# A change to a kernel

A Trainium2 kernel in Tile. Each change is traced through the code before it is run; then its result is given, and at the end why.

## The inputs

From the reference program:

~~~python
kernel_name = 'mk_conv_seq_d4_conv_nhwc128_d1afa3'
~~~

The reference program's inputs, by name, type and shape:

~~~text
x: float32 [4, 64, 64, 128]
L0_conv_qkv_w: float32 [128, 384]
L0_conv_qkv_b: float32 [384]
L0_conv_proj_w: float32 [128, 128]
L0_conv_proj_b: float32 [128]
L0_conv_rpb: float32 [4, 13, 13]
L0_conv_g1_w: float32 [128, 64]
L0_conv_g1_b: float32 [64]
L0_conv_g2_w: float32 [64, 1]
L0_conv_g2_b: float32 [1]
L1_conv_gn_scale: float32 [128]
L1_conv_gn_bias: float32 [128]
L1_conv_wq: float32 [128, 128]
L1_conv_bq: float32 [128]
L1_conv_wk: float32 [128, 128]
L1_conv_bk: float32 [128]
L1_conv_wv: float32 [128, 128]
L1_conv_bv: float32 [128]
L1_conv_wo: float32 [128, 128]
L1_conv_bo: float32 [128]
L2_conv_W_left: float32 [128, 128]
L2_conv_b_left: float32 [128]
L2_conv_W_right: float32 [128, 128]
L2_conv_b_right: float32 [128]
L2_conv_W_gate: float32 [128, 128]
L2_conv_b_gate: float32 [128]
L2_conv_W_eq: float32 [128, 128]
L2_conv_b_eq: float32 [128]
L2_conv_W_out: float32 [128, 128]
L2_conv_b_out: float32 [128]
L2_conv_ln_scale: float32 [128]
L2_conv_ln_bias: float32 [128]
L3_conv_Win: float32 [128, 512]
L3_conv_conv_w: float32 [256, 1, 3, 3]
L3_conv_conv_b: float32 [256]
L3_conv_Wxproj: float32 [256, 10]
L3_conv_dt_weight: float32 [4, 256, 8]
L3_conv_A_log: float32 [1024, 1]
L3_conv_D_param: float32 [1024]
L3_conv_dt_bias: float32 [1024]
L3_conv_gamma: float32 [256]
L3_conv_beta: float32 [256]
L3_conv_Wout: float32 [256, 128]
~~~

## The kernel

This version passes the check below. Parts that the changes do not touch are left out, as marked.

~~~python
from contextlib import ExitStack
import concourse.bass as bass
import concourse.tile as tile
from concourse import mybir
from concourse.masks import make_identity
from concourse._compat import with_exitstack
F32 = mybir.dt.float32
AF = mybir.ActivationFunctionType
ALU = mybir.AluOpType
AX = mybir.AxisListType
PSUM = bass.MemoryType.PSUM
DRAM = bass.MemoryType.DRAM
P = 128
B, H, W, C = 4, 64, 64, 128
L = H * W
NT = L // P
BR, BC = 8, 16
CH = 512
NCH = L // CH
HEADS, HD, KS = 4, 32, 7
NEG = -1.0e30
GH = 64
DI = 256
RANK = 8
NDBL = RANK + 2
MA = {}
MB = {}
COL = {}
ROW = {}
def _layout(into, parts):
    at = 0
    for name, n in parts:
        into[name] = (at, at + n)
        at += n
    return at
NMA = _layout(MA, [("qkv", 384), ("proj", 128), ("g1", GH), ("wq", 128), ("wk", 128), ("right", 128), ("gate", 128),
                   ("out", 128), ("group", 128), ("wv", 128), ("wo", 128), ("left", 128), ("eq", 128), ("cmask", 64)])
NMB = _layout(MB, [("win", 512), ("wout", 256), ("wx", 2 * NDBL)])
NCOL = _layout(COL, [("bq0", 1), ("bk0", 1), ("g1b", 1), ("g2w", 1), ("gn_s", 1), ("gn_b", 1), ("bq", 1), ("bk", 1),
                     ("b_left", 1), ("b_right", 1), ("b_gate", 1), ("b_eq", 1), ("ln_s", 1), ("ln_b", 1),
                     ("conv_b", 2), ("a_log", 8), ("d", 8), ("dt_b", 8), ("gamma", 2), ("beta", 2)])
NROW = _layout(ROW, [("bv0", 128), ("proj_b", 128), ("b_out", 128), ("g2b", 1), ("bv", 128), ("bo", 128)])
RC = CH // W
SC = 2 * CH
class Early:
    pass
def region(n, dy, dx):
    return max(0, -dy - RC * n), min(RC, H - dy - RC * n), max(0, -dx), min(W, W - dx)
@with_exitstack
def conv_seq(ctx, tc, x, mata, matb, cols, rows, rpb, dtw, convw, sel, out):
    nc = tc.nc
    xf = x.rearrange("b h w c -> b (h w) c")
    of = out.rearrange("b h w c -> b (h w) c")
    dram = ctx.enter_context(tc.tile_pool(name="dram", bufs=1, space=DRAM))
    const = ctx.enter_context(tc.tile_pool(name="const", bufs=1))
    x3_d = [dram.tile([P, L], F32, name=f"x3_d{b}") for b in range(B)]
    def stored(name):
        return [[dram.tile([P, L], F32, name=f"{name}{b}_{f}") for f in range(2)] for b in range(B)]
    ub_d, zf_d = stored("ub_d"), stored("zf_d")
    dbl_d = [dram.tile([NDBL, L], F32, name=f"dbl_d{b}") for b in range(B)]
    ct_d = [dram.tile([1, L], F32, name=f"ct_d{b}") for b in range(B)]
    gw_d, bw_d = dram.tile([P, 2, C], F32, name="gw_d"), dram.tile([P, C], F32, name="bw_d")
    y_d = [
        [
            [[dram.tile([P, SC], F32, name=f"y{t}_{b}{f}{n}") for n in range(L // SC)] for f in range(2)]
# ... lines 66 to 69 left out
    ident = const.tile([P, P], F32, name="ident")
    make_identity(nc, ident)
    col = const.tile([P, NCOL], F32, name="col")
    nc.sync.dma_start(col, cols)
    def cl(name, i=0, n=1, p=P):
        a = COL[name][0] + i
        return col[0:p, a:a + n]
    dt = const.tile([P, DI], F32, name="dt")
    nc.sync.dma_start(dt, dtw)
    na = const.tile([P, 2 * B], F32, name="na")
    nc.scalar.activation(na, cl("a_log", n=2 * B), AF.Exp)
    nc.vector.tensor_scalar(na, na, -1.0, None, ALU.mult)
    big = ctx.enter_context(tc.tile_pool(name="big", bufs=1))
    def ring(shape, name):
        return big.tile(shape, F32, name=name, tag="ring", bufs=5)
# ... lines 85 to 90 left out
):
    nc = tc.nc
    wp = ctx.enter_context(tc.tile_pool(name="wa", bufs=1))
    tmp = ctx.enter_context(tc.tile_pool(name="tmp", bufs=2))
    sml = ctx.enter_context(tc.tile_pool(name="sml", bufs=3))
    psp = ctx.enter_context(tc.tile_pool(name="psA", bufs=1, space=PSUM))
    def ps_s(shape, name):
        return psp.tile(shape, F32, name=name, tag="s", bufs=4)
    def ps_t(shape, name):
        return psp.tile(shape, F32, name=name, tag="t", bufs=2)
    def ps_o(shape, name):
        return psp.tile(shape, F32, name=name, tag="o", bufs=2)
    nma, nrow = MA["wv"][0], ROW["bv"][0]
    ma = wp.tile([P, nma], F32, name="ma")
    nc.sync.dma_start(ma, mata[:, 0:nma])
    row = wp.tile([P, nrow], F32, name="row")
# ... lines 107 to 110 left out
    def m(name, p=P):
        a, e = MA[name]
        return ma[0:p, a:e] if e <= nma else once[0:p, a - nma:e - nma]
    def rw(name, tiles=None):
        a, e = ROW[name]
        r = row[:, a:e] if e <= nrow else once[:, NMA - nma + a - nrow:NMA - nma + e - nrow]
        return r if tiles is None else r.unsqueeze(1).to_broadcast([P, tiles, r.shape[-1]])
    def load_x(b, xt=None, tiles=(0, NT)):
        if xt is None:
            xt = ring([P, NT, C], f"x_{b}")
        src = xf[b].rearrange("(r w) c -> r w c", w=W)
        for j in range(*tiles):
            r, c = BR * (j // 4), BC * (j % 4)
            nc.sync.dma_start(xt[:, j, :], src[r:r + BR, c:c + BC, :])
        return xt
    x_next = load_x(0, tiles=(0, 8))
    cols_of = (19, 22, 19)
    t_d = [dram.tile([BC, HEADS, 2 * KS - 1, n], F32, name=f"t_d{k}") for k, n in enumerate(cols_of)]
    queues = [nc.sync, nc.gpsimd]
    def dma(dst, src):
        queues.reverse()
        return queues[0].dma_start(dst, src)
    neg = tmp.tile([4 * BC, (2 * KS - 1) * 22], F32, name="neg", tag="c512", bufs=9)
# ... lines 134 to 148 left out
    win = wp.tile([P, 2 * DI], F32, name="win")
    nc.sync.dma_start(win, matb[:, MB["win"][0]:MB["win"][1]])
    wx = wp.tile([P, 2, HD], F32, name="wx")
    nc.gpsimd.memset(wx, 0.0)
    cc = wp.tile([P, 2, 9], F32, name="cc0")
# ... lines 154 to 157 left out
    kept_row = wp.tile([P, 2, W], F32, name="kept_row")
    w_le = wp.tile([P, P], F32, name="w_le")
    nc.vector.tensor_tensor(w_le, m("left"), m("eq"), ALU.add)
    b_le = wp.tile([P, 1], F32, name="b_le")
    nc.vector.tensor_tensor(b_le, cl("b_left"), cl("b_eq"), ALU.add)
    b_rs = wp.tile([P, 1], F32, name="b_rs")
    nc.vector.tensor_scalar(b_rs, cl("b_right"), float(W), None, ALU.mult)
    ng2b = wp.tile([P, 1], F32, name="ng2b")
    nc.vector.tensor_scalar(ng2b, rw("g2b"), -1.0, None, ALU.mult)
    sbq0 = wp.tile([P, 1], F32, name="sbq0")
    nc.vector.tensor_scalar(sbq0, cl("bq0"), HD ** -0.5, None, ALU.mult)
    ones = wp.tile([P, P], F32, name="ones")
    nc.vector.memset(ones, 1.0)
    wv_t = tmp.tile([P, P], F32, name="wv_t", tag="c512", bufs=9)
    wvo = wp.tile([P, P], F32, name="wvo")
    vrow = wp.tile([P, C], F32, name="vrow")
    bqk = wp.tile([P, 2], F32, name="bqk")
    spread = tmp.tile([P, 2, P], F32, name="spread", tag="c512", bufs=9)
# ... lines 176 to 193 left out
    def transpose_tiles(src, j0, dst, evac):
        pt = ps_t([P, 4, P], "pt")
        for k in range(4):
            nc.tensor.transpose(pt[:, k, :], src[:, j0 + k, :], ident)
        evac(dst, pt.rearrange("p k t -> p (k t)"))
    def reach(at, n, size):
        first = min(max(at - KS // 2, 0), size - KS)
        return first, min(max(at + n - 1 - KS // 2, 0), size - KS) + KS - first
    def edge(at, n, size):
        return 0 if at == 0 else 2 if at + n == size else 1
    def in_blocks(t, n=4):
        return t.rearrange("p (r b c) -> p r b c", b=n, c=BC)
    v_d = [dram.tile([L, C], F32, name=f"v_d{b}") for b in range(B)]
    edge_d = {}
    def fill_bias(dst, rv, cv, at):
        nk, d = cols_of[cv], dst.rearrange("p (h k) -> p h k", h=HEADS)
        src = t_d[cv].rearrange("q h d k -> q h (d k)")
        first = reach(at, BR, H)[0]
        for qr in range(BR):
            start = reach(at + qr, 1, H)[0]
            to, fr = start - first, start - (at + qr) + KS - 1
            dma(d[BC * qr:BC * qr + BC, :, to * nk:(to + KS) * nk], src[:, :, fr * nk:(fr + KS) * nk])
    def edge_bias(rv):
        t = wp.tile([P, HEADS * 11 * 60], F32, name="be", tag="be")
        if rv in edge_d:
            nc.sync.dma_start(t, edge_d[rv])
        else:
# ... lines 221 to 226 left out
            edge_d[rv] = dram.tile([P, HEADS * 11 * 60], F32, name=f"edge_d{rv}")
            nc.sync.dma_start(edge_d[rv], t)
        return t
    def bias_tiles():
        return [wp.tile([P, HEADS * 14 * n], F32, name=f"bias_m{k}", tag=f"bm{k}") for k, n in enumerate(cols_of)]
    bias_m = bias_tiles()
    bias_d = [dram.tile([P, HEADS * 14 * n], F32, name=f"bias_d{k}") for k, n in enumerate(cols_of)]
# ... lines 234 to 241 left out
    def layer_0(b, xt, edge_t):
        qT = big.tile([P, NT, P], F32, name=f"qT0_{b}", tag="qT")
        kT = big.tile([P, H, W], F32, name=f"kT0_{b}", tag="kT")
        vs = big.tile([P, 30, C], F32, name=f"v0_{b}", tag="v")
        hT = ring([P, L], f"hT_{b}")
        st = sml.tile([P, NCH, 6], F32, name="st1", tag="st1", bufs=1)
        gate = sml.tile([P, NT], F32, name="gate", tag="gate", bufs=2)
        q0, k0, v0 = (MA["qkv"][0] + C * k for k in range(3))
        def pin(ins):
            return tc.keep_in_program_order(ins)
        part_of = {}
        def take_in(n, part):
# ... lines 254 to 257 left out
            if part == 0:
# ... lines 259 to 261 left out
                x = part_of[n] = tmp.tile([P, CH], F32, name="xT", tag="xT", bufs=4)
# ... lines 263 to 276 left out
            elif part == 2:
# ... lines 278 to 281 left out
                vt = tmp.tile([P, 4, C], F32, name="vt", tag="c512", bufs=9)
                pin(nc.vector.tensor_tensor(vt, pv, rw("bv0", 4), ALU.add))
                nc.sync.dma_start(v_d[b][CH * n:CH * n + CH, :].rearrange("(k p) c -> p k c", p=P), vt)
            else:
                x = part_of.pop(n)
                pg = ps_o([GH, CH], "pg")
                pin(nc.tensor.matmul(pg, lhsT=m("g1"), rhs=x, start=True, stop=True))
                g1 = tmp.tile([GH, 4, P], F32, name="g1", tag="g1")
# ... lines 290 to 293 left out
        def gate_of(n):
            g1 = part_of.pop(n)
            pg2 = ps_o([P, 4], "pg2")
            for k in range(4):
                pin(nc.tensor.matmul(pg2[:, k:k + 1], lhsT=g1[:, k, :], rhs=cl("g2w", p=GH), start=True, stop=True))
            g = gate[:, 4 * n:4 * n + 4]
            pin(nc.scalar.activation(g, pg2, AF.Exp, bias=ng2b, scale=-1.0))
            pin(nc.vector.tensor_scalar(g, g, 1.0, None, ALU.add))
            pin(nc.vector.reciprocal(g, g))
        def hand_on(n):
            pt = ps_t([P, 4, P], "pt")
            for k in range(4):
                pin(nc.tensor.transpose(pt[:, k, :], xt[:, 4 * n + k, :], ident))
            pin(nc.scalar.copy(hT[:, bass.ts(n, CH)], pt.rearrange("p k t -> p (k t)")))
        def statistics(n):
            pin(nc.vector.bn_stats(st[:, n, :], hT[:, bass.ts(n, CH)]))
        def bias_in(i):
            gb = tmp.tile([P, C], F32, name="gb", tag="gb")
            nc.gpsimd.tensor_scalar(gb, rw("proj_b"), gate[:, i:i + 1], 1.0, ALU.mult, ALU.mult)
            nc.gpsimd.tensor_tensor(xt[:, i, :], xt[:, i, :], gb, ALU.add)
        trios, blocks, edges = {}, {}, {0: edge_t}
        def score(i):
# ... lines 316 to 338 left out
            mx = sml.tile([P, HEADS], F32, name="mx0", tag="mx0", bufs=4)
# ... lines 340 to 354 left out
        def soften(i, heads):
            k = blocks[i]
            if heads[0] == 0:
                k.sm = sml.tile([P, HEADS], F32, name="sm0", tag="sm0", bufs=4)
            for h in heads:
                pin(nc.scalar.activation(
                    k.pr[:, h], k.pr[:, h], AF.Exp, bias=k.mx[:, h:h + 1], accum_out=k.sm[:, h:h + 1]
                ))
        def normalise(i):
            k = blocks[i]
            pin(nc.vector.reciprocal(k.sm, k.sm))
            for h in range(HEADS):
                nc.gpsimd.tensor_scalar(k.pr[:, h], k.pr[:, h], k.sm[:, h:h + 1], 1.0, ALU.mult, ALU.mult)
            k.prT = []
        def by_key(i, g, evac):
            k = blocks[i]
            if g < len(k.tiles):
                at, n, _ = k.tiles[g]
                pt = ps_t([P, HEADS, P], "pt0")
                for h in range(HEADS):
                    pin(nc.tensor.transpose(pt[0:n, h, :], k.pr[:, h, at:at + n], ident))
                prT = tmp.tile([P, HEADS, P], F32, name="prT0", tag="c512", bufs=9)
                pin(evac(prT[0:n], pt[0:n]))
                k.prT.append(prT)
        def value(i):
            k = blocks[i]
            po = ps_o([P, P], "po0")
            for g, (at, n, slot) in enumerate(k.tiles):
                for h in range(HEADS):
                    hp = slice(HD * h, HD * h + HD)
                    pin(nc.tensor.matmul(
                        po[hp, :], lhsT=vs[0:n, slot, hp], rhs=k.prT[g][0:n, h, :],
                        start=(g == 0), stop=(g == len(k.tiles) - 1),
                    ))
            k.oT = tmp.tile([P, P], F32, name="oT0", tag="oT")
            pin(nc.scalar.copy(k.oT, po))
        def project(i):
            k = blocks.pop(i)
            pp = ps_o([P, C], "pp0")
            pin(nc.tensor.matmul(pp, lhsT=k.oT, rhs=m("proj"), start=True, stop=True))
            pin(nc.vector.scalar_tensor_tensor(xt[:, i, :], pp, gate[:, i:i + 1], xt[:, i, :], ALU.mult, ALU.add))
# ... lines 396 to 399 left out
        for i in range(-3, NT + 5):
# ... lines 401 to 406 left out
            if 0 <= i - 2 < NT:
                project(i - 2)
            if 0 <= i < NT:
                by_key(i, 0, nc.scalar.copy)
# ... lines 411 to 426 left out
    def layer_1(b, xt, hT, st, between):
        mv = sml.tile([P, 2], F32, name="mv1", tag="mv1", bufs=1)
# ... lines 429 to 431 left out
        gm = sml.tile([P, 1], F32, name="gm", tag="gm", bufs=1)
        nc.vector.tensor_copy(gm, pm)
        dv = sml.tile([P, 1], F32, name="dv", tag="dv", bufs=1)
        nc.vector.tensor_tensor(dv, mv[:, 0:1], gm, ALU.subtract)
        vv = sml.tile([P, 1], F32, name="vv", tag="vv", bufs=1)
# ... lines 437 to 439 left out
        sd = sml.tile([P, 1], F32, name="sd", tag="sd", bufs=1)
        nc.vector.tensor_scalar(sd, pvar, 1e-6, None, ALU.add)
        nc.scalar.activation(sd, sd, AF.Sqrt)
        ga = sml.tile([P, 1], F32, name="ga", tag="ga", bufs=1)
        nc.vector.reciprocal(ga, sd)
        nc.vector.tensor_tensor(ga, ga, cl("gn_s"), ALU.mult)
        qT = big.tile([P, L], F32, name=f"qT1_{b}", tag="qT")
        kT = big.tile([P, L], F32, name=f"kT1_{b}", tag="kT")
        v = big.tile([P, NT, C + 1], F32, name=f"v1_{b}", tag="v")
# ... lines 449 to 464 left out
        G = 4
        class Block:
            pass
        def start(i):
            k = Block()
            k.st = ring([P, NT, P], "st")
            k.mx = tmp.tile([P, G, P], F32, name="mx1", tag="mx1")
            return k
        def score(i, k, g):
            ps = ps_s([P, G, P], "sc1")
            for r in range(G):
                nc.tensor.matmul(
                    ps[:, r, :], lhsT=kT[:, bass.ts(G * g + r, P)], rhs=qT[:, bass.ts(i, P)], start=True, stop=True
                )
            nc.scalar.copy(k.st[:, G * g:G * g + G, :], ps)
            if g > 0:
                nc.vector.tensor_tensor(k.mx, k.st[:, 0:G, :] if g == 1 else k.mx, ps, ALU.max)
        def fold(k):
            mx = k.mx
            for n in (2, 1):
                nc.vector.tensor_tensor(mx[:, 0:n, :], mx[:, 0:n, :], mx[:, n:2 * n, :], ALU.max)
        def turn_maxima(k):
            pt = ps_t([P, P], "pt1")
            nc.tensor.transpose(pt, k.mx[:, 0, :], ident)
            nm = sml.tile([P, 1], F32, name="nm1", tag="nm1")
            nc.vector.tensor_reduce(nm, pt, AX.X, ALU.max, negate=True)
            k.dm = tmp.tile([P, P], F32, name="dm1", tag="dm1")
            nc.vector.tensor_scalar(k.dm, ident, nm, None, ALU.mult)
        def soften(k):
            pb = ps_t([P, P], "pb1")
            nc.tensor.matmul(pb, lhsT=ones, rhs=k.dm, start=True, stop=True)
            for h in range(2):
                part = k.st[:, 16 * h:16 * h + 16, :]
                nc.vector.tensor_tensor(part, part, pb.unsqueeze(1).to_broadcast([P, 16, P]), ALU.add)
                nc.scalar.activation(part, part, AF.Exp)
        def value(k, g):
            if g == 0:
                k.po = ps_o([P, C + 1], "po1")
            for j in range(G * g, G * g + G):
                nc.tensor.matmul(k.po, lhsT=k.st[:, j, :], rhs=v[:, j, :], start=(j == 0), stop=(j == NT - 1))
        def finish(i, k):
            ri = sml.tile([P, 1], F32, name="ri1", tag="ri1")
            nc.vector.reciprocal(ri, k.po[:, C:C + 1])
            nc.vector.scalar_tensor_tensor(xt[:, i, :], k.po[:, 0:C], ri, xt[:, i, :], ALU.mult, ALU.add)
# ... lines 509 to 526 left out
    def by_block(t, order):
        return t.rearrange("p (b r c) -> p " + order, b=4, c=BC)
    eps = wp.tile([P, 1], F32, name="eps2")
    nc.vector.memset(eps, 1e-5)
    fresh = {}
    def layer_2(b, xt):
        kept = {}
        def turn(n):
            xT = tmp.tile([P, CH], F32, name="x2T", tag="c512", bufs=9)
            transpose_tiles(xt, 4 * n, xT, nc.scalar.copy)
            rs = sml.tile([P, CH // W], F32, name="rs", tag="rs")
            nc.vector.tensor_reduce(rs, by_block(xT, "r b c"), AX.XY, ALU.add)
            kept[n] = xT, rs
        def mix(n):
# ... lines 541 to 543 left out
            rt = sml.tile([P, CH // W], F32, name="rt", tag="rt")
# ... lines 545 to 547 left out
            sg = tmp.tile([P, CH], F32, name="sg", tag="c512", bufs=9)
# ... lines 549 to 551 left out
            o1 = tmp.tile([P, CH], F32, name="o1", tag="c512", bufs=9)
# ... lines 553 to 559 left out
        def add(n):
# ... lines 561 to 566 left out
            mv = sml.tile([P, 4, 2], F32, name="mv2", tag="mv2")
            for k in range(4):
                st = sml.tile([P, 6], F32, name="st2", tag="st2")
                nc.vector.bn_stats(st, xt[:, 4 * n + k, :])
                nc.vector.bn_aggr(mv[:, k, :], st)
            rd = sml.tile([P, 4], F32, name="rd2", tag="rd2")
# ... lines 573 to 575 left out
        def norm(n):
# ... lines 577 to 581 left out
            if stays:
                x3 = fresh[n] = tmp.tile([P, CH], F32, name="x3k", tag="g1")
            else:
                x3 = tmp.tile([P, CH], F32, name="x3", tag="c512", bufs=9)
# ... lines 586 to 594 left out
    def by_image_rows(t):
        return t.rearrange("p (i j) -> p i j", j=W)
    def front(b):
        xh = wp.tile([P, 2, 2, RC + 2, W], F32, name="xh", tag="be")
        accs = [wp.tile([P, 2, CH], F32, name=f"acc{k}", tag=f"bm{2 * k}") for k in range(2)]
        u0 = wp.tile([P, 2, CH], F32, name="u0", tag="bm1")
        x_of, parts_of, sums, u_of = {}, [], {}, {}
        def at_end(i, n):
            return i == B - 1 and n >= 4
        def by_product(i, n):
            return n == 3 or at_end(i, n)
        def load(i, n):
            if at_end(i, n):
                x_of[i, n] = fresh.pop(n)
                return
            x = x_of[i, n] = tmp.tile([P, CH], F32, name="xc", tag="g1")
            nc.sync.dma_start(x, x3_d[i][:, bass.ts(n, CH)])
        def project(i, n):
            me = n & 1
            for f in range(2):
                pi = ps_s([P, CH], "pi")
                nc.tensor.matmul(pi, lhsT=win[:, P * f:P * f + P], rhs=x_of[i, n], start=True, stop=True)
                nc.scalar.copy(xh[:, me, f, 1:RC + 1, :], by_image_rows(pi))
            row = nc.vector if at_end(i, n) and n > 5 else nc.gpsimd
            if n == 4 and i < b:
                nc.gpsimd.tensor_copy(xh[:, me, :, 0, :], kept_row)
            elif n > 0:
                row.tensor_copy(xh[:, me, :, 0, :], xh[:, 1 - me, :, RC, :])
                row.tensor_copy(xh[:, 1 - me, :, RC + 1, :], xh[:, me, :, 1, :])
        def project_row(i, n):
            me = n & 1
            x = tmp.tile([P, W], F32, name="xr", tag="oT")
            nc.sync.dma_start(x, x3_d[i][:, CH * n:CH * n + W])
            pi = ps_t([P, 2, W], "pr3")
            for f in range(2):
                nc.tensor.matmul(pi[:, f, :], lhsT=win[:, P * f:P * f + P], rhs=x, start=True, stop=True)
            nc.scalar.copy(xh[:, 1 - me, :, RC + 1, :], pi)
            nc.gpsimd.tensor_copy(kept_row, xh[:, 1 - me, :, RC, :])
        def silu(i, n, to, of):
            ins = nc.scalar.activation(to, of, AF.Silu)
            if not at_end(i, n):
                tc.keep_in_program_order(ins)
        def gate(i, n):
            x = x_of.pop((i, n))
            for f in range(2):
                pz = ps_s([P, CH], "pz")
                nc.tensor.matmul(pz, lhsT=win[:, DI + P * f:DI + P * f + P], rhs=x, start=True, stop=True)
                zf = tmp.tile([P, CH], F32, name="zf", tag="c512", bufs=9)
                silu(i, n, zf, pz)
                nc.sync.dma_start(zf_d[i][f][:, bass.ts(n, CH)], zf)
        def tap(n, f, dy, dx):
            r0, r1, c0, c1 = region(n, dy, dx)
            t = 3 * (dy + 1) + dx + 1
            acc = by_image_rows(accs[n & 1][:, f, :])[:, r0:r1, c0:c1]
            return acc, xh[:, n & 1, f, 1 + r0 + dy:1 + r1 + dy, c0 + dx:c1 + dx], cc[:, f, t:t + 1]
        def begin(n, f):
            acc, x, c = tap(n, f, 0, 0)
            nc.scalar.activation(acc, x, AF.Identity, bias=cl("conv_b", f), scale=c)
        def taps(i, n):
            v = (1, 0) if n < NCH - 1 else (-1, 0)
            gp, ve = [v, (-1, 1), (1, -1), (1, 1)], [(-v[0], 0), (0, -1), (0, 1), (-1, -1)]
            return (gp[:2], ve + gp[2:]) if i == B - 1 and n in (5, 7) else (gp, ve)
        def multiply(i, n, f, which):
            for k in which:
                dy, dx = taps(i, n)[0][k]
                acc, x, c = tap(n, f, dy, dx)
                if k == 0:
                    sums[n, f] = tmp.tile([P, CH], F32, name="gsum", tag="c512", bufs=9)
                    nc.scalar.activation(by_image_rows(sums[n, f]), x, AF.Copy, scale=c)
                else:
                    p = tmp.tile([P, CH], F32, name="tp", tag="xT", bufs=4)
                    p = by_image_rows(p)[:, 0:acc.shape[1], 0:acc.shape[2]]
                    nc.scalar.activation(p, x, AF.Copy, scale=c)
                    parts_of.append((i, n, f, k, p))
        def add_parts():
            for i, n, f, k, p in parts_of:
                of = taps(i, n)[0]
                r0, r1, c0, c1 = region(n, *of[k])
                a = by_image_rows(sums[n, f])[:, r0:r1, c0:c1]
                nc.gpsimd.tensor_tensor(a, a, p, ALU.add)
                if k == len(of) - 1:
                    acc = accs[n & 1][:, f, :]
                    nc.gpsimd.tensor_tensor(acc, acc, sums.pop((n, f)), ALU.add)
            parts_of.clear()
        def add_taps(i, n, f):
            for dy, dx in taps(i, n)[1]:
                acc, x, c = tap(n, f, dy, dx)
                nc.vector.scalar_tensor_tensor(acc, x, c, acc, ALU.mult, ALU.add)
        def diagonals():
            dg = x_of["dg"] = ring([P, 2, 9, P], "dg")
            for f in range(2):
                for t in range(9):
                    nc.gpsimd.tensor_scalar(dg[:, f, t, :], ident, cc[:, f, t:t + 1], None, ALU.mult)
        def convolve_by_pe(i, n, f, part=None):
            if part != 1:
                sums[n, f] = ps_o([P, CH], "pc3")
            ps = sums[n, f]
            order = [(dy, dx) for dy in (-1, 0, 1) for dx in (-1, 0, 1) if (dy, dx) != (0, 0)]
            order = order[5:] if part == 1 else [(0, 0)] + order
            for k, (dy, dx) in enumerate(order):
                r0, r1, c0, c1 = region(n, dy, dx)
                if dy == 1 and part is not None:
                    r0, r1 = (RC - 1, RC) if part else (0, RC - 1)
                ins = nc.tensor.matmul(
                    by_image_rows(ps)[:, r0:r1, c0:c1], lhsT=x_of["dg"][:, f, 3 * (dy + 1) + dx + 1, :],
                    rhs=xh[:, n & 1, f, 1 + r0 + dy:1 + r1 + dy, c0 + dx:c1 + dx], start=(k == 0 and part != 1),
                    stop=(k == len(order) - 1 and part != 0),
                )
                if k == 0:
                    tc.keep_in_program_order(ins)
        def activate(i, n, apart=False):
            if apart:
                u_of[i, n] = [tmp.tile([P, CH], F32, name="u1", tag="c512", bufs=9) for _ in range(2)]
                for f in range(2):
                    if i == B - 1 and (n, f) in ((6, 0), (6, 1), (7, 0)):
                        nc.scalar.activation(u_of[i, n][f], sums.pop((n, f)), AF.Silu, bias=cl("conv_b", f))
                    else:
                        silu(i, n, u_of[i, n][f], accs[n & 1][:, f, :])
            else:
                u_of[i, n] = [u0[:, f, :] for f in range(2)]
                silu(i, n, u0, accs[n & 1])
        def sum_of(i, n, f, b):
            at = L - CH * (n + 1) if i & 1 else CH * n
            return y_d[(i ^ b) >> 1][b][f][at // SC][:, at % SC:at % SC + CH]
        def copy_du(i, n):
            m = (L - CH * (n + 2)) // SC
            for f in range(2):
                for b2 in range(B):
                    if b2 != i - 1:
                        nc.sync.dma_start(y_d[(i ^ b2) >> 1][b2][f][m], y_d[(i ^ (i - 1)) >> 1][i - 1][f][m])
        def lower(i, n):
            lo, hi = CH * n, CH * n + CH
            u = u_of[i, n]
            pd = ps_t([P, P], "pd")
            for f in range(2):
                for g in range(4):
                    nc.tensor.matmul(
                        pd[HD * g:HD * g + HD, :], lhsT=wx[:, f, :], rhs=u[f][:, bass.ts(g, P)],
                        start=(f == 0), stop=(f == 1),
                    )
            dq = tmp.tile([P, P], F32, name="dq", tag="gb")
            nc.scalar.copy(dq, pd)
            for g in range(4):
                nc.sync.dma_start(dbl_d[i][:, lo + P * g:lo + P * g + P], dq[HD * g:HD * g + NDBL, :])
            if by_product(i, n):
                pb = ps_s([P, CH], "pb3")
                for g in range(4):
                    r = HD * g + RANK
                    nc.tensor.matmul(
                        pb[:, bass.ts(g, P)], lhsT=ident[:, r:r + 1].to_broadcast([P, P]), rhs=dq, start=True, stop=True
                    )
            else:
                bb = x_of[i, n, "b"] = tmp.tile([P, CH], F32, name="bb0", tag="c512", bufs=9)
                nc.sync.dma_start(bb, dbl_d[i][RANK:RANK + 1, lo:hi][0].partition_broadcast(P))
            for f in range(2):
                du = tmp.tile([P, CH], F32, name="du", tag="c512", bufs=9)
                nc.scalar.activation(du[:, ::-1] if i & 1 else du, u[f], AF.Copy, scale=cl("d", 2 * i + f))
                if i & 1:
                    nc.gpsimd.dma_start(sum_of(i, n, f, i - 1), du, accum_op=ALU.add)
                else:
                    nc.sync.dma_start(sum_of(i, n, f, i), du)
            if by_product(i, n):
                times_b(i, n, pb, nc.vector)
        def times_b(i, n, bb, engine):
            for f, u in enumerate(u_of.pop((i, n))):
                engine.tensor_tensor(u, u, bb, ALU.mult)
                nc.sync.dma_start(ub_d[i][f][:, bass.ts(n, CH)], u)
        def turn_c(i, part):
            if part == 0:
                ct = x_of["c"] = tmp.tile([W, 2, W], F32, name="ct", tag="gb")
                nc.sync.dma_start(ct[:, 0, :], by_image_rows(dbl_d[i][RANK + 1:RANK + 2, :])[0])
            else:
                ct = x_of.pop("c")
                pt = ps_t([W, W], "pt3")
                nc.tensor.transpose(pt, ct[:, 0, :], ident[0:W, 0:W])
                nc.scalar.copy(ct[:, 1, :], pt)
                nc.sync.dma_start(by_image_rows(ct_d[i])[0], ct[:, 1, :])
        def output_weights():
            a = MB["wout"][0]
            wo, gw, bb, bw = (tmp.tile([P, 2, C], F32, name=k, tag="c512", bufs=9) for k in ("wo3", "gw0", "bb3", "bw0"))
            nc.sync.dma_start(wo, matb[:, a:a + 2 * C].rearrange("p (f c) -> p f c", f=2))
            pb = ps_t([P, C], "pw3")
            for f in range(2):
                nc.vector.tensor_scalar(gw[:, f, :], wo[:, f, :], cl("gamma", f), None, ALU.mult)
                nc.vector.tensor_copy(bb[:, f, :], cl("beta", f).to_broadcast([P, P]))
                nc.tensor.matmul(pb, lhsT=bb[:, f, :], rhs=wo[:, f, :], start=(f == 0), stop=(f == 1))
            nc.vector.tensor_copy(bw[:, 0, :], pb)
            nc.vector.memset(bb[:, 0, :], 1.0 / DI)
            pg = ps_t([P, C], "pw3")
            for f in range(2):
                nc.tensor.matmul(pg, lhsT=bb[:, 0, :], rhs=gw[:, f, :], start=(f == 0), stop=(f == 1))
            for f in range(2):
                nc.vector.tensor_tensor(gw[:, f, :], gw[:, f, :], pg, ALU.subtract)
            nc.sync.dma_start(gw_d, gw)
            nc.sync.dma_start(bw_d, bw[:, 0, :])
        whole = [(b - 1, 4 + j) for j in range(4)] if b > 0 else [None] * 4
        whole += [(b, j) for j in range(4)]
        takes = [[(b - 1, 4), (b - 1, 5)], [(b - 1, 6)], [(b - 1, 7)]] if b > 0 else [[], [], []]
        takes += [[(b, j)] for j in range(4)] + [[(b, 4)] if b == B - 1 else []]
        u_at = [4 * k + 7 for k in range(6)] + [30, 32 + (b == B - 1)]
        def convolve(i, n, fs, half):
            for f in fs:
                if half == 0:
                    begin(n, f)
                multiply(i, n, f, range(len(taps(i, n)[0]))[2 * half:2 * half + 2])
            for f in fs if half else []:
                add_taps(i, n, f)
        def end(i):
            c = B - 1
            if i in (30, 34, 38):
                n = i // 4 - 2
                load(c, n)
                project(c, n)
            if i == 31:
                gate(c, 5)
            if i in (30, 31):
                convolve(c, 4, range(2), i - 30)
            if i == 34:
                convolve(c, 5, range(2), 0)
                convolve(c, 5, range(2), 1)
                activate(c, 4, True)
            if i in (35, 36):
                convolve_by_pe(c, 6, i - 35, 0)
            if i == 36:
                lower(c, 4)
                activate(c, 5, True)
            if i == 37:
                lower(c, 5)
                gate(c, 6)
            if i == 38:
                convolve(c, 7, (1,), 0)
                convolve(c, 7, (1,), 1)
                for f in range(2):
                    convolve_by_pe(c, 6, f, 1)
                activate(c, 6, True)
                convolve_by_pe(c, 7, 0)
                lower(c, 6)
                gate(c, 7)
            if i == 39:
                activate(c, 7, True)
            if i == 40:
                lower(c, 7)
                for n in (2, 4, 6):
                    copy_du(c, n)
            if i == NT:
                early.ub = big.tile([P, L], F32, name="ub_0", tag="qT")
                early.dbl, early.cb = ring([P, L], "dbl"), ring([P, L], "cb_0")
                for k in range(2):
                    nc.sync.dma_start(early.dbl[32 * k:32 * k + NDBL, :], dbl_d[k])
                for g in range(2):
                    nc.sync.dma_start(early.ub[:, bass.ts(g, L // 2)], ub_d[0][0][:, bass.ts(g, L // 2)])
                nc.sync.dma_start(early.cb, dbl_d[0][RANK + 1:RANK + 2, :][0].partition_broadcast(P))
        def turn(i):
            j, r = divmod(i, 4)
            add_parts()
            if i == -1:
                for c in takes[0]:
                    load(*c)
                return
            now = whole[j] if j < 8 else None
            if j < 8:
                if r == 0:
                    for c in takes[j]:
                        project(*c)
                    if j == 7 and b < B - 1:
                        project_row(b, 4)
                if now and j < 7:
                    convolve(*now, (r // 2,), r & 1)
                elif now and r < 2:
                    convolve(*now, range(2), r)
                if r == 3:
                    for c in takes[j]:
                        gate(*c)
                    for c in takes[j + 1] if j < 7 else []:
                        load(*c)
            for k, at in ((0, 16), (2, 28), (4, 32)):
                if i == at and whole[k] and whole[k][0] & 1:
                    copy_du(*whole[k])
            if b > 0 and i == 8 and (b - 1) & 1:
                copy_du(b - 1, 2)
            for c, at in zip(whole, u_at):
                if c and i == at:
                    activate(*c, at >= 32)
                if c and i == at + 1:
                    lower(*c)
                if c and i == at + 2 and not by_product(*c):
                    times_b(*c, x_of.pop((*c, "b")), nc.gpsimd)
            if b > 0 and i in (22, 24):
                turn_c(b - 1, (i - 22) // 2)
            if b == 0 and i == 3:
                output_weights()
            if b == B - 1 and i == 6:
                diagonals()
            if b == B - 1:
                end(i)
        return turn
    for t, d in zip(bias_m, bias_d):
        nc.sync.dma_start(d, t)
    coming = layer_0(0, x_next, edge_of[0])
    ahead = [x_next]
    for b in range(B):
        xt = ahead.pop(0)
        for _ in coming:
            pass
        parts = layer_2(b, xt)
        def between(i):
            n, part = divmod(i - 6, 4)
            if i == 6 and b + 1 < B:
                ahead.append(load_x(b + 1))
            if i >= 6 and n < NCH:
                parts[part](n)
            first_part(i)
            if b + 1 < B and i == NT + 1:
                edge_of[b + 1] = edge_bias(0)
            if b + 1 < B and i == NT + 3:
                bias_m[:] = bias_tiles()
                for t, d in zip(bias_m, bias_d):
                    nc.sync.dma_start(t, d)
        first_part = front(b)
        first_part(-1)
        layer_1(b, xt, *handed.pop(b), between)
        if b + 1 < B:
            coming = layer_0(b + 1, ahead[0], edge_of[b + 1])
        for i in range(NT + 2, NT + 6 if b + 1 < B else NT + 11):
            between(i)
            if b + 1 < B:
                next(coming)
                next(coming)
@with_exitstack
def layer_3(ctx, tc, of, dt, na, ident, cl, big, early, x3_d, ub_d, zf_d, y_d, dbl_d, ct_d, gw_d, bw_d):
    nc = tc.nc
    def pool(name, bufs=1, **kw):
        return tc.tile_pool(name=name, bufs=bufs, reuse_waits="tile", **kw)
    wp = ctx.enter_context(pool("wb"))
    gw = wp.tile([P, 2, C], F32, name="gw")
    bw = wp.tile([P, C], F32, name="bw")
    eps = wp.tile([P, 1], F32, name="eps")
    ct = wp.tile([W, 2, W], F32, name="ct")
    def place(name, tag, bufs=1):
        return big.tile([P, L], F32, name=name, tag=tag, bufs=bufs)
    dbl, ub_s, cb_s = early.dbl, [early.ub, wp.tile([P, L], F32, name="ub_1")], [early.cb, place("cb_1", "v")]
    ys = [place("y0", "kT")] + [place(f"y{b}", "ring", 5) for b in range(1, B)]
    nc.vector.memset(eps, 1e-5)
    bc_d = [[dbl_d[b][RANK:RANK + 1, :], dbl_d[b][RANK + 1:RANK + 2, :], ct_d[b]] for b in range(B)]
    def by_rows(t):
        return t.rearrange("p (i j) -> p i j", j=W)
    def turn_c(b, pt):
        nc.tensor.transpose(pt, ct[:, 0, :], ident[0:W, 0:W])
        nc.scalar.copy(ct[:, 1, :], pt)
        nc.sync.dma_start(by_rows(bc_d[b][2])[0], ct[:, 1, :])
    def load_ub(f, k):
        for g in range(2):
            half = bass.ts(g, L // 2)
            nc.sync.dma_start(ub_s[f][:, half], ub_d[k][f][:, half])
    def load_c(k, t):
        nc.sync.dma_start(cb_s[t], bc_d[k][1 + t][0].partition_broadcast(P))
    def turned(t):
        return t.rearrange("p (i j) -> p j i", j=W)
    def at(t, order, lo, hi):
        t = t[:, ::-1] if order & 1 else t
        t = turned(t) if order & 2 else t.rearrange("p (i j) -> p i j", j=W)
        return t[:, lo // W:hi // W, :]
    for b in range(2, B):
        nc.sync.dma_start(dbl[32 * b:32 * b + NDBL, :], dbl_d[b])
    NSC = L // SC
    with pool("s", 2) as sp, pool("psC", 2, space=PSUM) as psp:
        todo = []
        for k in range(B):
            one, two = k & 1, 1 - (k & 1)
            for part, f in enumerate((one, two, two, one)):
                loads = []
                if part == 0:
                    loads = [(load_ub, two, k), (load_c, k, 1)]
                elif part == 2 and k + 1 < B:
                    loads = [(load_c, k + 1, 0)]
                elif part == 3 and k + 1 < B:
                    loads = [(load_ub, two, k + 1)]
                for at_n in range(NSC):
                    n = NSC - 1 - at_n if k & 1 else at_n
                    todo.append((loads, [(f, k, 2 * (part >> 1) + q, n) for q in range(2)]))
                    loads = []
        def act(ins):
            return tc.keep_in_program_order(ins)
        def deltas(pair):
            pdt = [psp.tile([P, 2, CH], F32, name=f"pdt{j}", tag=f"dt{j}", bufs=1) for j in range(2)]
            for g in range(2):
                for j, (f, k, b, n) in enumerate(pair):
                    o, g0 = 32 * b, SC * n + CH * g
                    nc.tensor.matmul(
                        pdt[j][:, g, :], lhsT=dt[o:o + RANK, P * f:P * f + P],
                        rhs=at(dbl[o:o + RANK, :], k & 2, g0, g0 + CH), start=True, stop=True,
                    )
            parts = []
            for j, (f, k, b, n) in enumerate(pair):
                de = sp.tile([P, SC], F32, name="de", tag="de", bufs=4)
                act(nc.scalar.activation(
                    de, pdt[j].rearrange("p g t -> p (g t)"), AF.Softplus, bias=cl("dt_b", 2 * k + f)
                ))
                inp = sp.tile([P, SC], F32, name="inp", tag="inp", bufs=4)
                nc.gpsimd.tensor_tensor(
                    by_rows(inp), by_rows(de), at(ub_s[f], b ^ (k & 1), SC * n, SC * n + SC), ALU.mult
                )
                parts.append((de, inp))
            return parts
        def states():
            return psp.tile([P, SC], F32, name="h", tag="h")
        def decay(step, de, h=None):
            f, k = step[0:2]
            h = states() if h is None else h
            act(nc.scalar.activation(h, de, AF.Exp, scale=na[:, 2 * k + f:2 * k + f + 1]))
            return h
        ends, late = {}, []
        def back(f, k, b, n, inp, h):
            order = b ^ (k & 1)
            lo, hi = SC * n, SC * (n + 1)
            first, last = (NSC - 1, 0) if k & 1 else (0, NSC - 1)
            way = slice(None, None, -1) if k & 1 else slice(None)
            prev = 0.0 if n == first else ends[b]
            nc.vector.tensor_tensor_scan(h[:, way], h[:, way], inp[:, way], prev, ALU.mult, ALU.add)
            if n != last:
                ends[b] = sp.tile([P, 1], F32, name="end", tag="end", bufs=4)
                nc.vector.tensor_copy(ends[b], h[:, 0:1] if k & 1 else h[:, SC - 1:SC])
            cb = cb_s[b >> 1]
            c = (cb[:, ::-1] if order & 1 else cb)[:, lo:hi]
            flip = slice(None, None, -1) if b & 1 else slice(None)
            m = NSC - 1 - n if b & 1 else n
            there, here = y_d[k >> 1][b][f][m], ys[b][:, SC * m:SC * m + SC]
            if f == 1 and k == 2:
                nc.vector.tensor_tensor(here[:, flip], h, c, ALU.mult)
                late.append((here, there))
            else:
                yo = sp.tile([P, SC], F32, name="yo", tag="yo", bufs=6)
                nc.vector.tensor_tensor(yo[:, flip], h, c, ALU.mult)
                nc.gpsimd.dma_start(here if f == 1 and k == 3 else there, yo, accum_op=ALU.add)
        hs = [states() for _ in range(2)]
        parts = deltas(todo[0][1])
        hs = [decay(step, de, h) for step, (de, _), h in zip(todo[0][1], parts, hs)]
        for j, ((loads, pair), after) in enumerate(zip(todo, todo[1:] + [None])):
            for load, *args in loads:
                load(*args)
            coming = deltas(after[1]) if after else None
            if j > 0:
                hs = [decay(step, de) for step, (de, _) in zip(pair, parts)]
            if late and todo[j][1][0][0:2] != (1, 2):
                nc.gpsimd.dma_start(*late.pop(0), accum_op=ALU.add)
            for step, (_, inp), h in zip(pair, parts, hs):
                back(*step, inp, h)
            if j == 0:
                nc.sync.dma_start(gw, gw_d)
                nc.sync.dma_start(bw, bw_d)
                nc.sync.dma_start(ct[:, 0, :], by_rows(bc_d[B - 1][1])[0])
            if j == 18:
                turn_c(B - 1, psp.tile([P, 2, CH], F32, name="pt3", tag="dt0", bufs=1)[0:W, 0, 0:W])
            parts = coming
        assert not late
    with pool("o", 2) as op, pool("psD", 2, space=PSUM) as psp:
        def pin(ins):
            return tc.keep_in_program_order(ins)
        yts = [cb_s[0], ub_s[0], cb_s[1], ub_s[1]]
        gm = op.tile([P, 2, C + 1], F32, name="gm3", tag="gm3", bufs=1)
        nc.gpsimd.memset(gm[:, :, C:C + 1], 1.0 / DI)
        nc.gpsimd.tensor_copy(gm[:, :, 0:C], gw)
        chunks = [(b, n) for b in range(B) for n in range(NCH)]
        held = {}
        class Chunk:
            pass
        def load_turned(b):
            for m in range(NSC):
                pin(nc.sync.dma_start(yts[b][:, bass.ts(m, SC)], y_d[1][b][0][m]))
        def load(j):
            b, n = chunks[j]
            c = held[j] = Chunk()
            c.yl = op.tile([P, 2, CH], F32, name="yl", tag="yl", bufs=4)
            c.zc = op.tile([P, 2, CH], F32, name="zc", tag="zc", bufs=4)
            lo = L - CH * (n + 1) if b & 1 else CH * n
            for f in range(2):
                pin(nc.sync.dma_start(c.yl[:, f, :], y_d[0][b][f][lo // SC][:, lo % SC:lo % SC + CH]))
                pin(nc.sync.dma_start(c.zc[:, f, :], zf_d[b][f][:, bass.ts(n, CH)]))
        def add_turned(j):
            b, n = chunks[j]
            c = held[j]
            c.yc = op.tile([P, 2, CH], F32, name="yc", tag="yc", bufs=3)
            c.sum = None
            for f, yt in enumerate((yts[b], ys[b])):
                yn = c.yl[:, f, ::-1] if b & 1 else c.yl[:, f, :]
                yr = at(yt, 2 | b & 1, CH * n, CH * n + CH)
                if f == 0 and j % 4 == 2:
                    back_t = op.tile([P, CH], F32, name="back", tag="back", bufs=1)
                    pin(nc.scalar.copy(by_rows(back_t), yr))
                    c.sum = yn, back_t
                else:
                    nc.gpsimd.tensor_tensor(by_rows(c.yc[:, f, :]), by_rows(yn), yr, ALU.add)
        def times_gate(j):
            c = held[j]
            if c.sum is None:
                pin(nc.vector.tensor_tensor(c.yc, c.yc, c.zc, ALU.mult))
            else:
                ps = psp.tile([P, CH], F32, name="ysum", tag="s", bufs=1)
                for i, part in enumerate(c.sum):
                    pin(nc.tensor.matmul(ps, lhsT=ident, rhs=part, start=(i == 0), stop=(i == 1)))
                pin(nc.vector.tensor_tensor(c.yc[:, 0, :], ps, c.zc[:, 0, :], ALU.mult))
                pin(nc.vector.tensor_tensor(c.yc[:, 1, :], c.yc[:, 1, :], c.zc[:, 1, :], ALU.mult))
        def project(j, p):
            c = held[j]
            if p == 0:
                c.po = []
                c.var = op.tile([P, 4, 2], F32, name="var3", tag="var3", bufs=3)
            py = psp.tile([P, 2, DI], F32, name="py", tag="y", bufs=3)
            po = psp.tile([P, 2, C + 1], F32, name="po3", tag="o", bufs=4)
            for q in range(2):
                ts = bass.ts(2 * p + q, P)
                for f in range(2):
                    pin(nc.tensor.transpose(py[:, q, P * f:P * f + P], c.yc[:, f, ts], ident))
            for q in range(2):
                ts = bass.ts(2 * p + q, P)
                for f in range(2):
                    pin(nc.tensor.matmul(po[:, q, :], lhsT=c.yc[:, f, ts], rhs=gm[:, f, :], start=(f == 0), stop=(f == 1)))
            st = op.tile([P, 6], F32, name="st3", tag="st3", bufs=3)
            pin(nc.vector.bn_stats(st, py[:, 0, :]))
            pin(nc.vector.bn_aggr(c.var[:, 2 * p, :], st))
            nm = op.tile([P, 1], F32, name="nm3", tag="nm3", bufs=3)
            pin(nc.scalar.activation(nm, po[:, 1, C:C + 1], AF.Copy, scale=-1.0 / 16))
            sq = op.tile([P, DI], F32, name="sq3", tag="sq3", bufs=2)
            pin(nc.scalar.activation(
                sq, py[:, 1, :], AF.Square, bias=nm, scale=1.0 / 16, accum_out=c.var[:, 2 * p + 1, 1:2]
            ))
            c.po.append(po)
        def root(j):
            c = held[j]
            c.rd = op.tile([P, 4], F32, name="rd3", tag="rd3", bufs=3)
            pin(nc.scalar.activation(c.rd, c.var[:, :, 1], AF.Sqrt, bias=eps))
        def give_out(j, p):
            b, n = chunks[j]
            c = held[j]
            if p == 0:
                pin(nc.vector.reciprocal(c.rd, c.rd))
                c.ot = op.tile([P, 4, C], F32, name="ot", tag="ot", bufs=3)
# ... lines 1132 to 1142 left out
        for j in range(-2, last + 1):
            for i in range(3) if j == -2 else (j + 4,):
                if i < last:
                    load(i)
            if j in (0, 4):
                load_turned(2 if j == 0 else 3)
            if 0 <= j < last:
                project(j, 0)
            if 0 < j:
                give_out(j - 1, 0)
# ... lines 1153 to 1156 left out
            if 0 <= j < last:
                project(j, 1)
                root(j)
            if 0 < j:
# ... lines 1161 to 1163 left out
    def put(n, parts, where):
        a = np.zeros((P, n), np.float32)
        for name, value in parts.items():
            value = value.reshape(value.shape[0], -1)
            a[0:value.shape[0], where[name][0]:where[name][1]] = value
        return a
    def halves(a):
        return a.reshape(-1, P).T
# ... lines 1172 to 1212 left out
def kernel(**inputs):
# ... lines 1214 to 1218 left out
    args = {
        k: nc.dram_tensor(f"in_{k}", a.shape, mybir.dt.from_np(a.dtype), kind="ExternalInput").ap()
        for k, a in arrays.items()
    }
    out = nc.dram_tensor("out", (B, H, W, C), F32, kind="ExternalOutput").ap()
# ... lines 1224 to 1228 left out
~~~

## The check

Each version is built for the chip and then run in the instruction-level simulator with its race detector on. The run must end, and the outputs must be finite and agree with the reference within bounds. A version can fail by a data race, a semaphore race, a deadlock, NaN or inf, wrong values, a read of memory that it has not written, or a refusal by the build. The simulator fills memory that was never written with NaN and refuses most reads of bytes that still belong to an earlier tile. Tile gives a tile its slot at its first write; tiles of one tag take their slots in the order in which the code first writes them, while other ready work may be reordered; a deadlock over slots is found when the kernel is built. The race detector takes semaphore waits and drains, with what follows from them, as order. Queue order serves between TensorE's matmuls and transposes, except in the row-tile case below; on another engine it does not order a compute instruction's write after an earlier compute instruction's read, whatever the distance. It also counts as data races, when nothing orders them, two engines on one PSUM bank and 32-partition quadrant, reads included; two matmuls from different row tiles of one tiling mode into one bank and quadrant; and two Pool instructions in which different Q7 cores both read or both write the same 16 partitions, the cores being counted from each operand's start partition. A wait on an engine's compute instruction covers its earlier compute instructions. Most reads of SBUF or PSUM bytes last written under another tensor's name are refused, padding included.

## Change 1, to the kernel above

~~~diff
--- before.py
+++ after.py
@@ -846,15 +846,20 @@
                 nc.sync.dma_start(early.cb, dbl_d[0][RANK + 1:RANK + 2, :][0].partition_broadcast(P))
         def turn(i):
             j, r = divmod(i, 4)
-            add_parts()
+            if i >= 0:
+                add_parts()
+            if i == -2:
+                for c in takes[0]:
+                    load(*c)
+                return
             if i == -1:
                 for c in takes[0]:
-                    load(*c)
+                    project(*c)
                 return
             now = whole[j] if j < 8 else None
             if j < 8:
                 if r == 0:
-                    for c in takes[j]:
+                    for c in takes[j] if j > 0 else []:
                         project(*c)
                     if j == 7 and b < B - 1:
                         project_row(b, 4)
@@ -894,8 +899,11 @@
     ahead = [x_next]
     for b in range(B):
         xt = ahead.pop(0)
+        first_part = front(b)
+        first_part(-2)
         for _ in coming:
             pass
+        first_part(-1)
         parts = layer_2(b, xt)
         def between(i):
             n, part = divmod(i - 6, 4)
@@ -910,8 +918,6 @@
                 bias_m[:] = bias_tiles()
                 for t, d in zip(bias_m, bias_d):
                     nc.sync.dma_start(t, d)
-        first_part = front(b)
-        first_part(-1)
         layer_1(b, xt, *handed.pop(b), between)
         if b + 1 < B:
             coming = layer_0(b + 1, ahead[0], edge_of[b + 1])
~~~

### Trace

1. The diff, hunk by hunk.
 - `turn`, top: `add_parts()` now runs only for `i >= 0`. A new branch `i == -2` does `load(*c)`: `xc` tiles, pool `tmp`, tag `g1`. The branch `i == -1` now does `project(*c)`: PSUM tag `s`, `xh` (pool `wa`, tag `be`), `kept_row`.
 - `turn`, r == 0: j = 0 projects nothing.
 - Driver: `front(b)` and `first_part(-2)` move ahead of `for _ in coming`; `first_part(-1)` follows it.
 - Driver: the old creation and call before `layer_1` go.

2. `add_parts` at -1. `parts_of` is a new list in each `front(b)`, and only `multiply` appends to it, from `turn(0)` on. At -2 and -1 it would be empty. Closed by `parts_of, sums, u_of = {}, [], {}, {}` being local to `front`.

3. Projection count. For b = 0, `takes[0]` is `[]`, so nothing changes. For b = 1, `takes[0] = [(0, 4), (0, 5)]`: loaded at -2, projected at -1, gated at i = 3 (j = 0, r = 3). Each is projected once, because `takes[j] if j > 0 else []` drops the second. `convolve(0, 4, (0,), 0)` at i = 0 still follows both projections, so the halo row that chunk 5 gives chunk 4 is in place.

4. Source of the early loads. `load(0, 4)` reads `x3_d[0]`. `layer_2(0)` runs its parts in `between(i)` up to i = 37, where `divmod(31, 4)` gives n = 7, part 3. The store lines of `norm` are left out, but all calls precede `front(1)` in program order, so Tile sees the DRAM dependency. The source order closes there.

5. `xh` and tag `be`. `xh` is one slot, shared with the edge bias tiles. Its first write is the `nc.scalar.copy(xh...)` in `project` at -1, which comes after the whole of `layer_0(b)` in the code. Edge tiles made inside `layer_0` are written earlier, so the order in the tag is as before. `layer_1`'s printed lines do not use `be`. But the copy needs the last `be` tile released, so it cannot run before `layer_0(b)` has read its last edge bias.

6. Tag `g1`. Pool `tmp` has `bufs=2`, and neither `x = x_of[i, n] = tmp.tile(..., tag="g1")` nor `g1 = tmp.tile([GH, 4, P], ..., tag="g1")` overrides it. Two slots. At b = 1, the `xc` of (0,4) and of (0,5) take both at -2. Their readers are `project` at -1 and `gate` at i = 3. Does `layer_0(1)` still need a `g1` slot in between?

7. How far is `layer_0(1)` at that point? The tail calls `next(coming)` twice for each of i = 34..37: eight resumptions. `take_in(n, part)` has parts 0, 1, 2, 3 for NCH = 8 chunks, 32 calls, and part 3 makes one `g1` tile for each chunk. The `yield` lines and the calls to `take_in` are left out, so the exact chunk reached is not visible. The visible loop is `range(-3, NT + 5)`, 40 trips, interleaved with a rolling `vs` of 30 slots, and `for _ in coming` exists to drain the rest. If one part or one trip goes with each resumption, about two chunks are done and around six `g1` tiles remain.

8. Can a remaining `g1` get a slot? It is first written after both `xc` in code order, so it waits for an `xc` to be released. Release of (0,4) needs the matmuls of `project` and of `gate`.
 - Project: two `ps_s` outputs evacuated into `xh`, which waits on the `be` release of step 5.
 - That release needs the edge-block scores of `layer_0(1)`, including the bottom ones, whose keys come from the late chunks.
 - Gate: its matmuls write `ps_s` tiles coded after all of `layer_0(1)`'s and `layer_1(1)`'s earlier ones in tag `s`.

9. The other side: the stuck `g1` feeds `gate_of(n)`, whose pinned `matmul`, `activation` and `reciprocal` hold everything pinned after them: scores, `soften`, `by_key`, `project(i)`. So `layer_0(1)` waits for `g1`, `g1` for `xc`, `xc` for gate matmuls in a PSUM tag behind `layer_0(1)`. That is a cycle. Reordering of ready work does not break it, since both slot order and pins are fixed.

10. The former order: the loads at -1 stood after the drain, so all `layer_0(b)` `g1` tiles preceded them, and `g1` had no such cycle.

11. Other moved pieces: `kept_row` is written by `project_row` in the previous turn at j = 7 and read at -1, before the next `project_row`; closed by `if n == 4 and i < b`. `copy_du` and `activate` are not moved.

12. Weighing: data flow is intact, with no new engine or operand kind. The two-slot tag `g1` is held across the rest of `layer_0(b)` for b = 1, 2, 3, while that layer still needs it. The only unseen point is how many chunks eight resumptions cover; all eight chunks is implausible. The forecast is a slot deadlock, found when the kernel is built.

Verdict before the run: it deadlocks (chance of passing: 4 in 100).

### Result

The version deadlocked.

~~~text
DeadlockException: Deadlock detected!
Tile v1_1_9833 (needed by I-9834, InstMemset from kernel.py::449) is waiting for a slot of tag 'v' of pool 'big' (bufs=1); all of that tag's slots are held by v0_1_7239.
Tile xh_7355 (needed by I-9804, InstTensorCopy from kernel.py::620) is waiting for a slot of tag 'be' of pool 'wa' (bufs=1); all of that tag's slots are held by be_7758.
Tile g1_7511 (needed by I-7512, InstActivation from kernel.py::290) is waiting for a slot of tag 'g1' (without tag= or offset=, a tile's tag is its name) of pool 'tmp' (bufs=2); all of that tag's slots are held by xc_7359, xc_7361.
If the tiles on a line above must be live at the same time, raise bufs= for their tag or give some of them another tag.
  line 1230, in kernel: with tile.TileContext(nc) as tc:
~~~

## Trying a fix

Steps 6 to 9 found it: `xc_7359` and `xc_7361` hold both `g1` slots, so `g1_7511` (I-7512) starves; `xh_7355` behind `be_7758` and `v1_1_9833` behind `v0_1_7239` follow. Early loads need slots `layer_0` leaves alone: `mx1`, if gated before `layer_1`.

~~~diff
--- before.py
+++ after.py
@@ -604,9 +604,9 @@
         def by_product(i, n):
             return n == 3 or at_end(i, n)
-        def load(i, n):
+        def load(i, n, tag="g1"):
             if at_end(i, n):
                 x_of[i, n] = fresh.pop(n)
                 return
-            x = x_of[i, n] = tmp.tile([P, CH], F32, name="xc", tag="g1")
+            x = x_of[i, n] = tmp.tile([P, CH], F32, name="xc", tag=tag)
             nc.sync.dma_start(x, x3_d[i][:, bass.ts(n, CH)])
         def project(i, n):
@@ -851,9 +851,11 @@
             if i == -2:
                 for c in takes[0]:
-                    load(*c)
+                    load(*c, tag="mx1")
                 return
             if i == -1:
                 for c in takes[0]:
                     project(*c)
+                for c in takes[0]:
+                    gate(*c)
                 return
             now = whole[j] if j < 8 else None
@@ -869,5 +871,5 @@
                     convolve(*now, range(2), r)
                 if r == 3:
-                    for c in takes[j]:
+                    for c in takes[j] if j > 0 else []:
                         gate(*c)
                     for c in takes[j + 1] if j < 7 else []:
~~~

`layer_0` keeps both `g1` slots. The two early `xc` tiles fit the two `mx1` slots: each is 512 floats per partition, so no space is added. Their last readers, `project` and `gate` at -1, precede the first `mx1` of `layer_1` in the code. The remaining risks are a left-out use of `mx1` in `layer_0`, which is unlikely, and the earlier pinned `silu` with its `c512` and `s` tiles. A pass is likely. Chance of passing: 83 in 100.

The patched version passed the check.

The run confirms that the early loads and `layer_0` no longer compete for `g1`; it was simulated, not run on a chip. The patch cures the fault. It gives up the former place of the first gates, at i = 3 inside `layer_1`. "Early loads need slots `layer_0` leaves alone" is too narrow: more `g1` slots could serve, space allowing. That `layer_0` leaves `mx1` alone was a guess at left-out lines. No hunk was tested alone.

## Why change 1 failed

The rule that decides it comes from the code and the slot rule stated under the check: tag `g1` has two slots (`bufs=2` on pool `tmp`), and its tiles take them in the code's first-write order. Before the change, `for _ in coming: pass` came ahead of the loads, so every `g1` tile of `layer_0(b)` preceded them in that order. So none of those tiles had to wait for a slot of the tiles loaded at -1.

On a chip. The build stops while the instructions are being ordered, so no program exists and nothing reaches a chip.

The trace in hindsight. The forecast was right. Steps 6 and 8 decided it.

Step 12 says "The only unseen point is how many chunks". Readers in `score` and parts of `take_in`, and the `yield` lines, are left out too.

Step 7's "around six" remaining is a guess; the result settles only that at least one `g1` tile was left. Step 9 puts the scores behind the pins on left-out lines. The patched version shows that loading ahead of the drain was not wrong in itself: doing so in the two-slot tag that `layer_0` still needed was.

To carry over. When a load is moved ahead of draining a generator, check each tag it shares with the generator's remaining tiles. Count the slots, and see whether the loaded tiles' last readers come after that remaining work.
